# A change to a kernel

A Trainium2 kernel in raw Bass. Each change is traced through the code before it is run; then its result is given, and at the end why.

## The inputs

From the reference program:

~~~python
kernel_name = 'mk_rec_standalone_d1_rec_r8_d56f49'
~~~

The reference program's inputs, by name, type and shape:

~~~text
r_feature_vals: float32 [1024, 39]
r_feature_ids: int32 [1024, 39]
L0_rec_emb: float32 [125000, 16]
L0_rec_bias_emb: float32 [125000, 1]
L0_rec_cin_W0: float32 [200, 1521]
L0_rec_cin_b0: float32 [200]
L0_rec_cin_W1: float32 [200, 3900]
L0_rec_cin_b1: float32 [200]
L0_rec_cin_W2: float32 [200, 3900]
L0_rec_cin_b2: float32 [200]
L0_rec_dnn_W0: float32 [400, 624]
L0_rec_dnn_b0: float32 [400]
L0_rec_dnn_W1: float32 [400, 400]
L0_rec_dnn_b1: float32 [400]
L0_rec_fc_W: float32 [1, 800]
L0_rec_fc_b: float32 [1]
~~~

## The kernel

This version passes the check below. Parts that the changes do not touch are left out, as marked.

~~~python
from contextlib import ExitStack
import concourse.bass as bass
from concourse import mybir
P = 128
BATCH = 1024
FIELDS = 39
DIM = 16
VOCAB = 125000
EMB_COLS = DIM + 1
OUTS = 200
HID = 100
DNN = 400
TILES = BATCH // P
CHUNKS = TILES * DIM
SHIFTS = FIELDS // 2 + 1
PAIRS = SHIFTS * FIELDS
K_LAYER = [PAIRS, HID * FIELDS, HID * FIELDS]
KT = [-(-(k + 1) // P) for k in K_LAYER]
COL0 = [2 * OUTS * sum(KT[:n]) for n in range(3)]
QUARTER = 32
H_QUARTER = HID // 4
Q_COLS = QUARTER * KT[1]
GROUP = 4
DENSE_K = [FIELDS * DIM, DNN]
# ... lines 25 to 30 stand in the diff
ALU = mybir.AluOpType
ACT = mybir.ActivationFunctionType
AX_X = mybir.AxisListType.X
H_MAIN = 96
M_MAIN = 31
M_ALL = 60
XT_COLS = 64
ONE = FIELDS
BLOCK_M = 8
LAST_T = KT[1] - 1
SPARE = 24
L0_ROWS = 3 * FIELDS
L0_SLOTS = KT[0] + 1
ORDER = [("P", 0), ("D", 0), ("D", 1), ("P", 1), ("D", 2), ("D", 3), ("P", 2), ("D", 4), ("D", 5), ("P", 3),
         ("D", 6), ("D", 7), ("P", 4), ("D", 8), ("D", 9), ("P", 5), ("D", 10), ("D", 11)]
LAST = CHUNKS - 1
PRING, DRING, BANKS = 3, 4, 3
def layer_of(kind, g):
    return g // 2 if kind == "P" else 1 + g // 6
def tiles_of(kind, g):
    if kind == "P":
        return range(GROUP * (g % 2), min(GROUP * (g % 2) + GROUP, KT[0] if g < 2 else KT[1]))
    return range(2 * GROUP + GROUP * (g % 6), min(3 * GROUP + GROUP * (g % 6), KT[1]))
def present(i):
    if not isinstance(i, int):
# ... lines 56 to 62 stand in the diff
    first = {-1: 0, 0: 2, CHUNKS - 1: 6 * (CHUNKS - 1) - 2, CHUNKS: 6 * CHUNKS - 6}
    return first.get(i, 6 * i) + k
def d_num(i, d):
    if not isinstance(i, int):
# ... lines 67 to 76 left out
def rec_kernel(nc, x_store, vals, ids, table, w0_ab, w0_ba, w1, w2, d0, d0_b, d1, d1_b, fc_w, fc_b, out):
    with ExitStack() as ctx:
        def sb(name, shape, dt):
            return ctx.enter_context(nc.sbuf_tensor(name, shape, dt))
        def sem(name):
            return ctx.enter_context(nc.semaphore(name))
        W = sb("W", [P, 2 * OUTS * sum(KT)], F32R)
        xrep = sb("xrep", [P, 2, KT[1], P], F32)
        l0x = sb("l0x", [P, L0_SLOTS, P], F32)
        prod_p = sb("prod_p", [P, PRING, GROUP * P], F32)
# ... lines 87 to 90 left out
        raw = sb("raw", [P, FIELDS * EMB_COLS], F32)
        xin = sb("xin", [P, DIM, XT_COLS], F32)
        xt = sb("xt", [P, DIM, 2, QUARTER], F32)
        val = sb("val", [P, TILES * FIELDS], F32)
        idi = sb("idi", [P, TILES * FIELDS], I32)
        idx = sb("idx", [P, FIELDS], I32)
        fbias = sb("fbias", [P, TILES * FIELDS], F32)
        ident = sb("ident", [P, P], F32)
# ... lines 99 to 109 left out
        odd = [None, sb("odd1", [P, 3, OUTS], F32), sb("odd2", [P, 3, OUTS], F32)]
        idf = prod_p[:, 0, 0:TILES * FIELDS]
        neg = prod_p[:, 1, 0:TILES * FIELDS]
# ... lines 113 to 117 left out
        at = COL0[1] + DKT * 2 * DNN
# ... lines 119 to 131 left out
        D_PIECES = [(0, 3, D0_AT), (3, NK, D0_AT + 3 * DNN), (NK, NK + 2, 0), (NK + 2, DKT, 3 * BLOCK_M * P)]
# ... lines 133 to 135 left out
        dense_spent = acc_lo[:].rearrange("p n o -> p (n o)")[:, 0:DNN]
        acc = [ctx.enter_context(nc.psum_tensor(f"acc{n}", [P, 512], F32)) for n in range(3)]
        hrep = [ctx.enter_context(nc.psum_tensor(f"hrep{n + 1}", [P, 4, P], F32)) for n in range(2)]
        prod_d = [ctx.enter_context(nc.psum_tensor(f"prod_d{n}", [P, GROUP * P], F32)) for n in range(BANKS)]
# ... lines 140 to 146 stand in the diff
        dense_in = x_store.rearrange("a b -> (a b)").rearrange("(k r n) -> k r n", k=TILES, n=P)
        s_small = sem("small_loaded")
        s_fc = sem("fc_loaded")
        s_lin = [sem(f"weights_in_rows{n}") for n in range(3)]
        s_w = [sem(f"weights_loaded{n}") for n in range(3)]
        s_pad = sem("pads_set")
        s_wsum = sem("w0_summed")
# ... lines 154 to 160 stand in the diff
        s_idx = sem("idx_copied")
        s_gather = sem("rows_gathered")
# ... lines 163 to 169 stand in the diff
        s_prod_d = sem("d_products")
        s_hi_p = sem("p_high")
        s_hi_d = sem("d_high")
        s_lo_p = sem("p_low")
# ... lines 174 to 202 left out
        def weights(layer):
            return W[:, COL0[layer]:COL0[layer] + KT[layer] * 2 * OUTS].rearrange(
                "p (k two o) -> p k two o", two=2, o=OUTS)
        def raw_weights(layer, a, b):
            if layer == 0:
                return raw0[0][:, a:b, :]
            if a >= ODD:
# ... lines 210 to 254 stand in the diff
                for j in range(3):
                    x = field_rows(c, 0, M_ALL)
                    sp.dma_start(l0x[FIELDS * j:FIELDS * (j + 1), 0, :],
                                 bass.AP(tensor=x.tensor, offset=x.offset, ap=[[P, FIELDS], [1, P]])).then_inc(
                                     s_l0x, 16)
                    x = field_rows(c, KT[0] * j, FIELDS)
                    sp.dma_start(l0x[FIELDS * j:FIELDS * (j + 1), 1:L0_SLOTS, :],
                                 bass.AP(tensor=x.tensor, offset=x.offset,
                                         ap=[[P, FIELDS], [P, KT[0]], [1, P]])).then_inc(s_l0x, 16)
            def load_block(c, buf, e):
                n = min(BLOCK_M, M_MAIN - BLOCK_M * e)
                t0 = BLOCK_M * e
                sp.dma_start(xrep[0:H_MAIN, buf, t0:t0 + n, :].rearrange("p t n -> p (t n)"),
                             field_rows(c, t0, n).partition_broadcast(H_MAIN)).then_inc(s_xblk[e], 16)
                if e < 3:
                    sp.dma_start(xrep[H_MAIN:P, buf, t0:t0 + BLOCK_M, :].rearrange("p t n -> p (t n)"),
# ... lines 271 to 278 stand in the diff
                    waited()
                    load_layer0(i + 2)
                full = 2 in present(i)
                if full:
                    sp.wait_ge(s_prod_d, d_num(i, 7) + 1)
                    waited()
                load_block(i + 1, buf, 1)
                if full:
                    sp.wait_ge(s_prod_d, d_num(i, 9) + 1)
                    waited()
                load_block(i + 1, buf, 2)
                if full:
                    sp.wait_ge(s_prod_p, p_num(i, 5) + 1)
                    waited()
                load_block(i + 1, buf, 0)
                if full:
# ... lines 295 to 327 stand in the diff
            sp.dma_start(dense_bias[:, 0:DNN], d0_b.partition_broadcast(P)).then_inc(s_dbias, 16)
            sp.dma_start(dense_bias[:, DNN:2 * DNN], d1_b.partition_broadcast(P)).then_inc(s_dbias, 16)
            whole, rest = DENSE_K[0] // P, DENSE_K[0] % P
            def load_dense(tile):
                to = dx[tile].rearrange("p (t n) -> p t n", n=P)
# ... lines 333 to 338 stand in the diff
            for a, b, at in D_PIECES[0:2]:
                sp.dma_start(dense_raw(a, b, at), d0[:, a:b, :]).then_inc(s_draw[0], 16)
            sp.wait_ge(s_prod_p, p_num(LAST, 5) + 1)
            sp.wait_ge(s_prod_d, d_num(LAST, 11) + 1)
            for a, b, at in D_PIECES[2:4]:
                sp.dma_start(dense_raw(a, b, at), d1[:, a - NK:b - NK, :]).then_inc(s_draw[1], 16)
            sp.wait_ge(s_prod_p, p_num(CHUNKS, 5) + 1)
            sp.wait_ge(s_prod_d, d_num(CHUNKS, 11) + 1)
# ... lines 347 to 352 left out
        def _(pool):
            def waited():
                pool.sem_inc(s_mark, 1)
            def copy_idx(tile, nth):
                nc.gpsimd.tensor_copy(idx[:], idi[:, bass.ds(tile * FIELDS, FIELDS)]).then_inc(s_idx, 1)
                pool.wait_ge(s_idx, nth)
                waited()
            def gather(m):
                nc.gpsimd.indirect_dma_start(
                    out=raw[:, m * EMB_COLS:(m + 1) * EMB_COLS], out_offset=None, in_=table,
                    in_offset=bass.IndirectOffsetOnAxis(ap=idx[:, m:m + 1], axis=0)).then_inc(s_gather, 16)
            def scale(tile, reuse):
                pool.wait_ge(s_gather, tile * (16 * FIELDS) + 16 * FIELDS)
                waited()
                if reuse:
                    pool.wait_ge(s_xt, tile)
                    waited()
                rows = raw[:].rearrange("p (m d) -> p d m", d=EMB_COLS)
                v = val[:, bass.ds(tile * FIELDS, FIELDS)]
                more = M_ALL - FIELDS
                nc.gpsimd.tensor_tensor(xin[:, :, 0:FIELDS], rows[:, 0:DIM, :],
                                        v.unsqueeze(1).broadcast_to([P, DIM, FIELDS]), ALU.mult).then_inc(s_xin, 1)
                nc.gpsimd.tensor_tensor(xin[:, :, FIELDS:M_ALL], rows[:, 0:DIM, 0:more],
                                        v[:, 0:more].unsqueeze(1).broadcast_to([P, DIM, more]),
                                        ALU.mult).then_inc(s_xin, 1)
                nc.gpsimd.tensor_tensor(fbias[:, bass.ds(tile * FIELDS, FIELDS)], rows[:, DIM, :], v,
                                        ALU.mult).then_inc(s_xin, 1)
                pool.wait_ge(s_xin, 3 * tile + 3)
                waited()
# ... lines 382 to 388 stand in the diff
                elif k == 4:
                    pool.wait_ge(s_hrep[1], i * 2 - 1)
                if some(n - 2):
                    pool.wait_ge(s_lo_p, n - 2)
                a, count = tiles[0], len(tiles)
                to = prod_p[:, p_slot(i, k), 0:count * P].rearrange("p (t n) -> p t n", n=P)
# ... lines 395 to 400 left out
            def low(i, k):
                n, slot, cols = p_num(i, k), p_slot(i, k), len(tiles_of("P", k)) * P
                pool.wait_ge(s_hi_p, n + 1)
                nc.gpsimd.tensor_tensor(xlo_p[:, slot, 0:cols], prod_p[:, slot, 0:cols],
                                        xhi_p[:, slot, 0:cols].bitcast(F32), ALU.subtract).then_inc(s_lo_p, 1)
            def p_groups(i):
                return [g for kind, g in step_order(i) if kind == "P"]
            def step(i, par, ahead, rows=()):
                mine = p_groups(i)
                for at, k in enumerate(mine):
                    for m in rows[at * len(rows) // len(mine):(at + 1) * len(rows) // len(mine)]:
                        gather(m)
                    if at + 1 < len(mine):
                        product(i, par, mine[at + 1])
# ... lines 415 to 448 stand in the diff
            product(CHUNKS, 0, p_groups(CHUNKS)[0])
            step(CHUNKS, 0, None)
            pool.wait_ge(s_lo_p, p_num(CHUNKS, 5) + 1)
            nc.gpsimd.memset(prod_p[:, 0:2, DNN:GROUP * P], 0.0).then_inc(s_dpad, 1)
            def dense_weights_low(n):
                a, b, at = D_PIECES[n]
# ... lines 455 to 467 left out
        def _(pe):
# ... lines 469 to 471 left out
            def multiply(i, kind, g):
                layer, tiles = layer_of(kind, g), tiles_of(kind, g)
                c = i + 1 - layer
                if kind == "P":
                    pe.wait_ge(s_lo_p, p_num(i, g) + 1)
                    slot, hi_ring, lo_ring, done = p_slot(i, g), xhi_p, xlo_p, s_mm_p
                else:
                    pe.wait_ge(s_lo_d, d_num(i, g) + 1)
                    slot, hi_ring, lo_ring, done = d_slot(i, g), xhi_d, xlo_d, s_mm_d
# ... lines 481 to 488 stand in the diff
                    start, end = first and n == 0, last and t == tiles[-1]
                    if layer > 0 and t == LAST_T:
                        mm = pe.matmul(acc[layer][:, 0:2 * OUTS], hi, w, start=start, stop=end,
# ... lines 492 to 494 left out
                mm.then_inc(done, 1)
            def turn(l, c, i):
                pe.wait_ge(s_hbuf[l], c + 1)
                if not isinstance(c, int) or c > 0:
                    pe.wait_ge(s_prod_d, d_num(i, 5 + 6 * l) + 1)
                pe.transpose(hrep[l][:, 0, :], hbuf[l][:], ident[:]).then_inc(s_turn[l], 1)
            def step(i):
                layers = present(i)
                for kind, g in step_order(i):
                    multiply(i, kind, g)
                    if (kind, g) == ("P", 3) and 2 in layers and 0 in layers:
                        turn(0, i + 1, i)
                    if (kind, g) == ("D", 10) and 1 in layers:
                        turn(1, i, i)
                if layers == (0,) or layers == (0, 1):
# ... lines 510 to 517 stand in the diff
            with pe.Fori(2, LAST - 1) as i:
                step(i)
            step(LAST - 1)
            step(LAST)
            step(CHUNKS)
            def dense_first(tile):
                bank, s = acc[tile % 2], tile % 3
# ... lines 525 to 542 left out
            def dense_second(tile):
                bank, s = hrep[tile % 2][:].rearrange("p s n -> p (s n)"), tile % 2
# ... lines 545 to 563 left out
                    dense_turn(tile - 1)
            dense_turn(TILES - 1)
            dense_second(TILES - 2)
# ... lines 567 to 582 stand in the diff
                for to, src in zip(raw0, (lin_ab, lin_ba)):
                    for j in range(3):
                        n = min(KT[0], SHIFTS - KT[0] * j)
                        act.dma_start(to[FIELDS * j:FIELDS * (j + 1), 0:n, :],
# ... lines 587 to 621 stand in the diff
                    n, slot = p_num(i, g), p_slot(i, g)
                    act.wait_ge(s_prod_p, n + 1)
                    if some(n - (PRING - 1)):
                        act.wait_ge(s_mm_p, n - (PRING - 1))
                    nc.scalar.activation(xhi_p[:, slot, 0:cols], prod_p[:, slot, 0:cols], ACT.Copy).then_inc(s_hi_p, 1)
                else:
                    n, slot = d_num(i, g), d_slot(i, g)
                    act.wait_ge(s_prod_d, n + 1)
                    if some(n - (DRING - 1)):
                        act.wait_ge(s_mm_d, n - (DRING - 1))
                    nc.scalar.activation(xhi_d[:, slot, 0:cols], prod_d[d_bank(i, g)][:, 0:cols],
                                         ACT.Copy).then_inc(s_hi_d, 1)
# ... lines 634 to 662 left out
            def step(i):
                layers = present(i)
# ... lines 665 to 670 left out
                for kind, g in step_order(i):
                    if kind == "D":
                        high(i, kind, g)
                    elif g != p_groups[-1]:
# ... lines 675 to 680 stand in the diff
                        spread(1, i - 1, i - 1)
                    if (kind, g) == ("D", 4) and 0 in layers:
                        low_copy(0, i + 1, i)
# ... lines 684 to 705 left out
            def dense_weights_high(n):
                a, b, at = D_PIECES[n]
                act.wait_ge(s_draw[n // 2], 32)
                act.wait_ge(s_mm_p, p_num(LAST, 3) + 1)
                nc.scalar.activation(dense_w[:, a:b, 0, :], dense_raw(a, b, at), ACT.Copy).then_inc(s_dwhi, 1)
            def dense_high(tile):
                act.wait_ge(s_dx[tile], 32)
                if tile >= 3:
                    act.wait_ge(s_da, tile - 2)
# ... lines 715 to 732 stand in the diff
            step(LAST - 1)
            step(LAST)
            step(CHUNKS)
# ... lines 736 to 742 left out
            for tile in range(TILES):
# ... lines 744 to 746 left out
                nc.scalar.activation(dense_h[tile % 2][:, 0:DNN], acc[tile % 2][:, 0:DNN], ACT.Relu).then_inc(s_dh, 1)
                if tile + 3 < TILES:
                    dense_high(tile + 3)
                act.wait_ge(s_dt, tile + 1)
                if tile >= 2:
                    act.wait_ge(s_db, tile - 1)
# ... lines 753 to 786 stand in the diff
                    if layer > 0 and a == ODD:
                        nc.vector.tensor_tensor(lo[64:P, 2, :], hi[64:P, 2, :].bitcast(F32),
                                                hi[64:P, 2, :].bitcast(F32), ALU.subtract)
                        nc.vector.tensor_tensor(lo[0:64, 2, :], src[0:64, 2, :], hi[0:64, 2, :].bitcast(F32),
                                                ALU.subtract)
                        src, hi, lo = src[:, 0:2, :], hi[:, 0:2, :], lo[:, 0:2, :]
                    nc.vector.tensor_tensor(lo, src, hi.bitcast(F32), ALU.subtract).then_inc(s_wlo, 1)
            def product(i, par, d):
                n, layer, tiles = d_num(i, d), layer_of("D", d), tiles_of("D", d)
# ... lines 796 to 802 stand in the diff
                to = prod_d[d_bank(i, d)][:, 0:count * P].rearrange("p (t n) -> p t n", n=P)
                if d % 6 == 5:
                    h = hrep[layer - 1][:, 1:1 + count, :]
# ... lines 806 to 808 left out
                nc.vector.tensor_tensor(to, h, xrep[:, (par + layer - 1) % 2, a:a + count, :],
                                        ALU.mult).then_inc(s_prod_d, 1)
            def low(i, d):
                n, slot, bank = d_num(i, d), d_slot(i, d), prod_d[d_bank(i, d)]
                count = len(tiles_of("D", d))
# ... lines 814 to 821 left out
            def evacuate(layer, c):
# ... lines 823 to 827 left out
                nc.vector.scalar_tensor_tensor(
                    out=spent[:, 0:n], in0=acc[layer][:, o:o + n], scalar=0.0, in1=fcw[:, f:f + n],
                    op0=ALU.max, op1=ALU.mult,
                    accum_out=part[:, bass.ds(c + layer * CHUNKS, 1)]).then_inc(s_dot[layer], 1)
            def d_groups(i):
                return [g for kind, g in step_order(i) if kind == "D"]
            def step(i, par, ahead):
                layers, mine = present(i), d_groups(i)
                for at, d in enumerate(mine):
                    if at + 2 < len(mine):
                        product(i, par, mine[at + 2])
# ... lines 839 to 844 stand in the diff
                        evacuate(0, i + 1)
                    if d == 9 and 1 in layers:
                        evacuate(1, i)
                if layers == (0, 1):
# ... lines 849 to 870 stand in the diff
            evacuate(2, LAST - 1)
            product(CHUNKS, 0, d_groups(CHUNKS)[0])
            product(CHUNKS, 0, d_groups(CHUNKS)[1])
# ... lines 874 to 876 left out
            def dense_first_sum(tile):
                bank = acc[tile % 2][:, 0:DNN]
                dve.wait_ge(s_da, tile + 1)
                nc.vector.tensor_tensor(bank, bank, dense_bias[:, 0:DNN], ALU.add).then_inc(s_dasum, 1)
# ... lines 881 to 884 left out
            def dense_dot(tile):
                bank = hrep[tile % 2][:].rearrange("p s n -> p (s n)")[:, 0:DNN]
# ... lines 887 to 924 left out
        full = np.zeros((tiles * P, rows.shape[1]), np.float32)
# ... lines 926 to 935 left out
        used = H_QUARTER * FIELDS
        full = np.zeros((4, Q_COLS, OUTS), np.float32)
        full[:, :used] = a[f"L0_rec_cin_W{n}"].T.reshape(4, used, OUTS)
        full[0, used] = a[f"L0_rec_cin_b{n}"]
# ... lines 940 to 965 left out
~~~

## The check

Each version is built for the chip and then run in the instruction-level simulator with its race detector on. The run must end, and the outputs must be finite and agree with the reference within bounds. A version can fail by a data race, a semaphore race, a deadlock, NaN or inf, wrong values, a read of memory that it has not written, or a refusal by the build. The simulator fills memory that was never written with NaN and refuses most reads of bytes that still belong to an earlier tile.

## Change 1, to the kernel above

~~~diff
--- before.py
+++ after.py
@@ -25,6 +25,7 @@
 ROWS = [[P] * k for k in KT] + [[min(P, k - t) for t in range(0, k, P)] for k in DENSE_K]
 FIRST, SECOND = 3, 4
 DKT = len(ROWS[FIRST]) + len(ROWS[SECOND])
+EARLY = 4
 F32 = mybir.dt.float32
 F32R = mybir.dt.float32r
 I32 = mybir.dt.int32
@@ -56,7 +57,10 @@
         return (0, 1, 2)
     return tuple(n for n in range(3) if 0 <= i + 1 - n <= LAST)
 def step_order(i):
-    return [g for g in ORDER if layer_of(*g) in present(i)]
+    order = [g for g in ORDER if layer_of(*g) in present(i)]
+    if isinstance(i, int) and i == 0:
+        order.sort(key=lambda g: layer_of(*g))
+    return order
 def p_num(i, k):
     if not isinstance(i, int):
         return i * 6 + k
@@ -140,7 +144,6 @@
         def dram(name, shape):
             return nc.dram_tensor(name, shape, F32, kind="Internal").ap()
         xs = dram("xs", (CHUNKS, M_ALL, P))
-        xe = dram("xe", (CHUNKS, QUARTER, 6, P))
         lin_ab = dram("lin_ab", (KT[0] * P, OUTS))
         lin_ba = dram("lin_ba", (KT[0] * P, OUTS))
         lin = [None, dram("lin1", (HID * FIELDS, OUTS)), dram("lin2", (HID * FIELDS, OUTS))]
@@ -154,7 +157,12 @@
         s_whi = sem("weights_high")
         s_wlo = sem("weights_low")
         s_ident = sem("ident_set")
-        s_one = sem("ones_stored")
+        s_ids_in = sem("ids_loaded")
+        s_xt0 = sem("first_inputs_turned")
+        s_x0 = sem("first_inputs_stored")
+        s_pairs = sem("first_pairs_laid_out")
+        s_pt = sem("first_pairs_turned")
+        s_l0c = sem("first_layer0_inputs")
         s_ids = sem("ids_step")
         s_mark = sem("pool_waited")
         s_mark_sp = sem("sync_waited")
@@ -163,7 +171,7 @@
         s_xin = sem("inputs_scaled")
         s_xt = sem("inputs_turned")
         s_xs = sem("inputs_stored")
-        s_xe = sem("input_extras_stored")
+        s_din = sem("dense_inputs_stored")
         s_l0x = sem("layer0_inputs_loaded")
         s_xblk = [sem(f"input_block{n}_loaded") for n in range(4)]
         s_prod_p = sem("p_products")
@@ -210,45 +218,74 @@
                 return odd[layer][:, a - ODD:b - ODD, :]
             return weights(layer)[:, a:b, 1, :].bitcast(F32)
         ODD = KT[1] - 3
-        PIECES = [[(0, KT[0])]] + 2 * [[(0, 8), (8, 16), (16, ODD), (ODD, KT[1])]]
+        BLOCK_SEM = [32, 32, 32, 64]
+        PIECES = [[(0, KT[0])]] + 2 * [[(8, 16), (0, 8), (16, ODD), (ODD, KT[1])]]
         W_DONE = [1, 5, 9]
         LIN_DMAS = [2, 8, 8]
-        W_DMAS = [7, 17, 17]
+        W_DMAS = [7, 13, 13]
+        W2_AT = {3: 0, 4: 1, 5: 2, 6: 3}
+        W2_NEEDED = {("D", 6): 6, ("P", 4): 7, ("D", 8): 8, ("D", 11): 9}
+        def pairs(c):
+            return xrep[:, 1, :, :].rearrange("p t n -> p (t n)")[
+                :, c * L0_SLOTS * L0_ROWS:(c + 1) * L0_SLOTS * L0_ROWS].rearrange("p (s r) -> p s r", r=L0_ROWS)
+        def rows_of_weights(engine, layer, src):
+            used = H_QUARTER * FIELDS
+            full = used // QUARTER
+            for q in range(4):
+                rows = lin[layer][used * q:used * (q + 1), :]
+                engine.dma_start(rows[0:full * QUARTER, :].rearrange("(t s) o -> s t o", s=QUARTER),
+                                 src[QUARTER * q:QUARTER * (q + 1), 0:full, :]).then_inc(s_lin[layer], 16)
+                engine.dma_start(rows[full * QUARTER:used, :],
+                                 src[QUARTER * q:QUARTER * q + used - full * QUARTER, full, :]).then_inc(
+                                     s_lin[layer], 16)
+        def load_weights(engine, layer, src):
+            engine.wait_ge(s_lin[layer], 16 * LIN_DMAS[layer])
+            to, rest = raw_weights(layer, 0, ODD), odd[layer]
+            rows = lin[layer].rearrange("(h m) o -> h m o", m=FIELDS)
+            s = s_w[layer]
+            engine.dma_start(to[0:H_MAIN, :, :], rows[0:H_MAIN, 0:ODD, :]).then_inc(s, 16)
+            engine.dma_start(rest[0:H_MAIN, 0:2, :], rows[0:H_MAIN, ODD:LAST_T, :]).then_inc(s, 16)
+            for e in range(3):
+                engine.dma_start(to[H_MAIN:P, BLOCK_M * e:BLOCK_M * (e + 1), :],
+                                 rows[QUARTER * e:QUARTER * (e + 1), M_MAIN:FIELDS, :]).then_inc(s, 16)
+            for i in range(4):
+                engine.dma_start(to[H_MAIN + i:P:4, SPARE:ODD, :],
+                                 rows[H_MAIN + i, 0:QUARTER, :].rearrange("(j t) o -> j t o", t=4)).then_inc(s, 16)
+            engine.dma_start(rest[H_MAIN:P - 4, 0, :],
+                             rows[H_MAIN:HID, QUARTER:FIELDS, :].rearrange("i j o -> j i o")).then_inc(s, 16)
+            bias = H_QUARTER * FIELDS
+            engine.dma_start(rest[P - 4:P - 3, 0, :],
+                             src[bias % QUARTER:bias % QUARTER + 1, bias // QUARTER, :]).then_inc(s, 16)
+            engine.dma_start(rest[H_MAIN:P, 1, :], rows[64:H_MAIN, LAST_T, :]).then_inc(s, 16)
+            engine.dma_start(rest[:, 2, :],
+                             rows[0:64, LAST_T, :].unsqueeze(0).broadcast_to([2, 64, OUTS])).then_inc(s, 16)
         @block.sync
         def _(sp):
             def waited():
                 sp.sem_inc(s_mark_sp, 1)
-            sp.dma_start(idi[:], ids.rearrange("(p t) m -> p (t m)", p=P)).then_inc(s_small, 16)
+            sp.dma_start(idi[:], ids.rearrange("(p t) m -> p (t m)", p=P)).then_inc(s_ids_in, 16)
             sp.dma_start(val[:], vals.rearrange("(p t) m -> p (t m)", p=P)).then_inc(s_small, 16)
+            rows_of_weights(sp, 1, w1)
             sp.dma_start(fcw[:], fc_w.partition_broadcast(P)).then_inc(s_fc, 16)
             sp.dma_start(fcb[:], fc_b.partition_broadcast(P)).then_inc(s_fc, 16)
             sp.wait_ge(s_pad, 1)
-            sp.dma_start(xe[:, QUARTER - 4:QUARTER, 4, :],
-                         prod_p[:, 2, :].rearrange("p (r n) -> p r n", n=P)).then_inc(s_one, 16)
+            load_weights(sp, 1, w1)
+            def store_rows(first, at, count, done):
+                for q in range(4):
+                    for j, n in ((0, QUARTER), (1, M_ALL - QUARTER)):
+                        sp.dma_start(
+                            xs[bass.ds(first + at, count), QUARTER * j:QUARTER * j + n,
+                               QUARTER * q:QUARTER * (q + 1)].rearrange("d c b -> c d b"),
+                            xt[QUARTER * q:QUARTER * q + n, at:at + count, j, :]).then_inc(done, 16)
             def store_inputs(tile):
                 sp.wait_ge(s_xt, tile + 1)
                 waited()
-                for q in range(4):
-                    for j, n in ((0, QUARTER), (1, M_ALL - QUARTER)):
-                        sp.dma_start(
-                            xs[bass.ds(tile * DIM, DIM), QUARTER * j:QUARTER * j + n,
-                               QUARTER * q:QUARTER * (q + 1)].rearrange("d c b -> c d b"),
-                            xt[QUARTER * q:QUARTER * q + n, :, j, :]).then_inc(s_xs, 16)
-            def spread_inputs(tile):
+                store_rows(tile * DIM, 0, DIM, s_xs)
+            def store_dense_inputs(tile):
                 sp.wait_ge(s_xs, tile * 128 + 128)
                 waited()
-                to = xe[bass.ds(tile * DIM, DIM), :, :, :]
-                rows = xs[bass.ds(tile * DIM, DIM), :, :]
-                for i in range(4):
-                    sp.dma_start(to[:, i:QUARTER:4, 0:4, :].rearrange("d j t n -> d j (t n)"),
-                                 rows[:, 0:QUARTER, :].rearrange("d (j t) n -> d j (t n)", t=4)).then_inc(s_xe, 16)
-                    sp.dma_start(to[:, i:QUARTER - 4:4, 4, :],
-                                 rows[:, QUARTER:FIELDS, :]).then_inc(s_xe, 16)
-                sp.dma_start(to[:, :, 5, :], rows[:, LAST_T, :].unsqueeze(1).broadcast_to(
-                    [DIM, QUARTER, P])).then_inc(s_xe, 16)
                 sp.dma_start(dense_in[bass.ds(tile, 1), :, :].rearrange("k (d m) n -> (k d) m n", m=FIELDS),
-                             rows[:, 0:FIELDS, :]).then_inc(s_xe, 16)
-            XE_DMAS = 10
+                             xs[bass.ds(tile * DIM, DIM), 0:FIELDS, :]).then_inc(s_din, 16)
             def field_rows(c, at, count):
                 return xs[bass.ds(c, 1), at:at + count, :].rearrange("c m n -> (c m n)")
             def load_layer0(c):
@@ -271,8 +308,16 @@
                                  field_rows(c, M_MAIN, BLOCK_M).partition_broadcast(QUARTER)).then_inc(
                                      s_xblk[e], 16)
                 else:
-                    sp.dma_start(xrep[H_MAIN:P, buf, SPARE:SPARE + 6, :],
-                                 xe[bass.ds(c, 1), :, :, :].squeeze(0)).then_inc(s_xblk[e], 16)
+                    x = field_rows(c, 0, M_ALL)
+                    sp.dma_start(xrep[H_MAIN:P, buf, SPARE:SPARE + 4, :].rearrange("p t n -> p (t n)"),
+                                 bass.AP(tensor=x.tensor, offset=x.offset,
+                                         ap=[[4 * P, 8], [0, 4], [1, 4 * P]])).then_inc(s_xblk[e], 16)
+                    x = field_rows(c, QUARTER, M_ALL - QUARTER)
+                    sp.dma_start(xrep[H_MAIN:P - 4, buf, SPARE + 4, :],
+                                 bass.AP(tensor=x.tensor, offset=x.offset,
+                                         ap=[[P, 7], [0, 4], [1, P]])).then_inc(s_xblk[e], 16)
+                    sp.dma_start(xrep[H_MAIN:P, buf, SPARE + 5, :],
+                                 field_rows(c, LAST_T, 1).partition_broadcast(QUARTER)).then_inc(s_xblk[e], 16)
             def step(i, buf):
                 if not isinstance(i, int) or i + 2 <= LAST:
                     sp.wait_ge(s_prod_p, p_num(i, 1) + 1)
@@ -295,33 +340,30 @@
                     sp.wait_ge(s_prod_d, d_num(i, 11) + 1)
                     waited()
                 load_block(i + 1, buf, 3)
-            store_inputs(0)
-            sp.wait_ge(s_xs, 128)
-            load_layer0(0)
+            sp.wait_ge(s_xt0, 1)
+            store_rows(0, 0, EARLY, s_x0)
+            sp.wait_ge(s_x0, 128)
             sp.wait_ge(s_wlo, W_DONE[0])
-            for e in (1, 2, 0):
+            for e in (1, 2, 0, 3):
                 load_block(0, 0, e)
-            spread_inputs(0)
-            sp.wait_ge(s_prod_p, p_num(-1, 1) + 1)
-            load_layer0(1)
-            sp.wait_ge(s_one, 16)
-            sp.wait_ge(s_xe, 16 * XE_DMAS)
-            load_block(0, 0, 3)
+            sp.wait_ge(s_pt, 4)
             for e in (1, 2, 0, 3):
-                sp.wait_ge(s_xblk[e], 32)
                 load_block(1, 1, e)
             sp.wait_ge(s_prod_p, p_num(0, 1) + 1)
             load_layer0(2)
+            load_weights(sp, 2, w2)
+            sp.wait_ge(s_xt, 1)
+            store_rows(0, EARLY, DIM - EARLY, s_xs)
+            store_dense_inputs(0)
+            for e in range(4):
+                sp.wait_ge(s_xblk[e], BLOCK_SEM[e])
             step(1, 0)
             with sp.Fori(0, TILES - 1) as k:
                 for j in range(DIM):
-                    if j == 9:
+                    if j == 10:
                         store_inputs(k + 1)
-                    if j == 10:
-                        spread_inputs(k + 1)
-                    if j == 12:
-                        sp.wait_ge(s_xe, (k + 2) * (16 * XE_DMAS))
-                        waited()
+                    if j == 11:
+                        store_dense_inputs(k + 1)
                     step(k * DIM + (j + 2), (j + 1) % 2)
             for i in range(2 + DIM * (TILES - 1), LAST):
                 step(i, (i + 1) % 2)
@@ -333,6 +375,7 @@
                 sp.dma_start(to[:, 0:whole, :],
                              dense_in[tile, 0:whole * P, :].rearrange("(t p) n -> p t n", p=P)).then_inc(s_dx[tile], 16)
                 sp.dma_start(to[0:rest, whole, :], dense_in[tile, whole * P:DENSE_K[0], :]).then_inc(s_dx[tile], 16)
+            sp.wait_ge(s_din, 16 * TILES)
             load_dense(0)
             load_dense(1)
             sp.wait_ge(s_prod_d, d_num(LAST, 9) + 1)
@@ -382,7 +425,10 @@
             def product(i, par, k):
                 n, layer, tiles = p_num(i, k), layer_of("P", k), tiles_of("P", k)
                 if k == 0:
-                    pool.wait_ge(s_l0x, (i + 2) * 96)
+                    if isinstance(i, int) and i < 1:
+                        pool.wait_ge(s_l0c, (i + 2) * 2)
+                    else:
+                        pool.wait_ge(s_l0x, i * 96)
                 elif k == 2:
                     pool.wait_ge(s_hrep[0], (i + 1) * 2 - 1)
                     pool.wait_ge(s_xblk[0], (i + 1) * 32)
@@ -415,34 +461,36 @@
                     elif ahead is not None:
                         product(i + 1, 1 - par, ahead)
                     low(i, k)
-            FREE_AT = 7
+            FREE_AT = 8
+            COUNTS = [2] * 5 + [3] * 9 + [2]
+            BEFORE = sum(COUNTS[0:DIM - 1 - FREE_AT])
             def gathers(j):
-                for m in range(FIELDS):
-                    if m * (DIM - 1) // FIELDS == (j - FREE_AT - 1) % DIM:
+                n = (j - FREE_AT - 1) % DIM
+                if j != FREE_AT:
+                    for m in range(sum(COUNTS[0:n]), sum(COUNTS[0:n + 1])):
                         gather(m)
             nc.gpsimd.memset(ident[:], 0.0).then_inc(s_ident, 1)
             pool.wait_ge(s_ident, 1)
             nc.gpsimd.affine_select(out=ident[:], in_=ident[:], compare_op=ALU.not_equal, fill=1.0, base=0,
                                     pattern=[[-1, P]], channel_multiplier=1).then_inc(s_ident, 1)
             pool.wait_ge(s_ids, 4)
-            copy_idx(0, 1)
             for m in range(FIELDS):
                 gather(m)
-            pool.wait_ge(s_pad, 1)
-            scale(0, False)
-            copy_idx(1, 2)
+            pool.wait_ge(s_ids, 8)
+            pool.wait_ge(s_gather, 16 * FIELDS)
+            copy_idx(1, 1)
+            pool.wait_ge(s_xin, 3)
+            gather(0)
             product(-1, 1, 0)
             step(-1, 1, 0)
-            pool.wait_ge(s_one, 16)
-            early = [m for m in range(FIELDS) if m * (DIM - 1) // FIELDS < DIM - 1 - FREE_AT]
-            step(0, 0, 0, early[0:12])
-            step(1, 1, 0, early[12:])
+            step(0, 0, 0, range(1, 10))
+            step(1, 1, 0, range(10, BEFORE))
             with pool.Fori(0, TILES - 1) as k:
                 for j in range(DIM):
                     gathers(j)
                     if j == FREE_AT:
                         scale(k + 1, True)
-                        copy_idx((k + 2) % TILES, k + 3)
+                        copy_idx((k + 2) % TILES, k + 2)
                     step(k * DIM + (j + 2), j % 2, 0)
             for i in range(2 + DIM * (TILES - 1), CHUNKS):
                 step(i, i % 2, p_groups(i + 1)[0] if i < LAST else None)
@@ -481,8 +529,10 @@
                 first, last = (kind, g) in (("P", 0), ("D", 0), ("D", 6)), (kind, g) in (("P", 1), ("P", 3), ("D", 11))
                 if first and some(c):
                     pe.wait_ge((s_hbuf[0], s_hbuf[1], s_dot[2])[layer], c)
-                if first and isinstance(i, int) and c == 0:
+                if first and layer < 2 and isinstance(i, int) and c == 0:
                     pe.wait_ge(s_wlo, W_DONE[layer])
+                if layer == 2 and isinstance(i, int) and i == 1 and (kind, g) in W2_NEEDED:
+                    pe.wait_ge(s_wlo, W2_NEEDED[(kind, g)])
                 for n, t in enumerate(tiles):
                     w = W[:, COL0[layer] + t * 2 * OUTS:COL0[layer] + (t + 1) * 2 * OUTS]
                     hi, lo = hi_ring[:, slot, n * P:(n + 1) * P], lo_ring[:, slot, n * P:(n + 1) * P]
@@ -510,8 +560,16 @@
                     turn(0, i + 1, i)
                 if layers == (0, 1):
                     turn(1, i, i)
+            def first_inputs(c, banks):
+                pe.wait_ge(s_pairs, 2 * c + 2)
+                for n in range(L0_SLOTS):
+                    t = pe.transpose(banks[n // 4][0:L0_ROWS, n % 4 * P:(n % 4 + 1) * P], pairs(c)[:, n, :], ident[:])
+                    if n % 4 == 3:
+                        t.then_inc(s_pt, 1)
             pe.wait_ge(s_ident, 2)
             pe.wait_ge(s_pad, 1)
+            first_inputs(0, (prod_d[0], prod_d[1]))
+            first_inputs(1, (prod_d[2], acc[2]))
             step(-1)
             step(0)
             step(1)
@@ -567,16 +625,6 @@
             dense_second(TILES - 1)
         @block.scalar
         def _(act):
-            def rows_of_weights(layer, src):
-                used = H_QUARTER * FIELDS
-                full = used // QUARTER
-                for q in range(4):
-                    rows = lin[layer][used * q:used * (q + 1), :]
-                    act.dma_start(rows[0:full * QUARTER, :].rearrange("(t s) o -> s t o", s=QUARTER),
-                                  src[QUARTER * q:QUARTER * (q + 1), 0:full, :]).then_inc(s_lin[layer], 16)
-                    act.dma_start(rows[full * QUARTER:used, :],
-                                  src[QUARTER * q:QUARTER * q + used - full * QUARTER, full, :]).then_inc(
-                                      s_lin[layer], 16)
             def load_layer0_weights():
                 act.wait_ge(s_lin[0], 16 * LIN_DMAS[0])
                 act.wait_ge(s_pad, 1)
@@ -587,35 +635,13 @@
                                       src[KT[0] * FIELDS * j:KT[0] * FIELDS * j + n * FIELDS, :].rearrange(
                                           "(t a) o -> a t o", a=FIELDS)).then_inc(s_w[0], 16)
                 act.dma_start(raw0[0][L0_ROWS:L0_ROWS + 1, 0, :], lin_ab[PAIRS:PAIRS + 1, :]).then_inc(s_w[0], 16)
-            def load_weights(layer, src):
-                act.wait_ge(s_lin[layer], 16 * LIN_DMAS[layer])
-                to, rest = raw_weights(layer, 0, ODD), odd[layer]
-                rows = lin[layer].rearrange("(h m) o -> h m o", m=FIELDS)
-                s = s_w[layer]
-                act.dma_start(to[0:H_MAIN, :, :], rows[0:H_MAIN, 0:ODD, :]).then_inc(s, 16)
-                act.dma_start(rest[0:H_MAIN, 0:2, :], rows[0:H_MAIN, ODD:LAST_T, :]).then_inc(s, 16)
-                for e in range(3):
-                    act.dma_start(to[H_MAIN:P, BLOCK_M * e:BLOCK_M * (e + 1), :],
-                                  rows[QUARTER * e:QUARTER * (e + 1), M_MAIN:FIELDS, :]).then_inc(s, 16)
-                for i in range(4):
-                    act.dma_start(to[H_MAIN + i:P:4, SPARE:ODD, :],
-                                  rows[H_MAIN + i, 0:QUARTER, :].rearrange("(j t) o -> j t o", t=4)).then_inc(s, 16)
-                    act.dma_start(rest[H_MAIN + i:P - 4:4, 0, :],
-                                  rows[H_MAIN + i, QUARTER:FIELDS, :]).then_inc(s, 16)
-                bias = H_QUARTER * FIELDS
-                act.dma_start(rest[P - 4:P - 3, 0, :],
-                              src[bias % QUARTER:bias % QUARTER + 1, bias // QUARTER, :]).then_inc(s, 16)
-                act.dma_start(rest[H_MAIN:P, 1, :], rows[64:H_MAIN, LAST_T, :]).then_inc(s, 16)
-                for half in range(2):
-                    act.dma_start(rest[64 * half:64 * half + 64, 2, :], rows[0:64, LAST_T, :]).then_inc(s, 16)
-            def split_weights(layer):
+            def split_weights(layer, n):
+                a, b = PIECES[layer][n]
                 if layer == 0:
                     act.wait_ge(s_wsum, 1)
                 else:
                     act.wait_ge(s_w[layer], 16 * W_DMAS[layer])
-                for a, b in PIECES[layer]:
-                    nc.scalar.activation(weights(layer)[:, a:b, 0, :], raw_weights(layer, a, b),
-                                         ACT.Copy).then_inc(s_whi, 1)
+                nc.scalar.activation(weights(layer)[:, a:b, 0, :], raw_weights(layer, a, b), ACT.Copy).then_inc(s_whi, 1)
             def high(i, kind, g):
                 cols = len(tiles_of(kind, g)) * P
                 if kind == "P":
@@ -675,6 +701,10 @@
                         high(i, kind, g + 1)
                     elif 1 in layers and 2 in present(i + 1) and present(i + 1) != (2,):
                         high(i + 1, kind, 0 if 0 in present(i + 1) else 2)
+                    elif layers == (0,):
+                        high(i + 1, kind, 0)
+                    if isinstance(i, int) and i == 1 and kind == "D" and g in W2_AT:
+                        split_weights(2, W2_AT[g])
                     if (kind, g) == ("D", 2) and 1 in layers and not (isinstance(i, int) and i < 2):
                         low_copy(2, i - 2, i - 1)
                     if (kind, g) == ("D", 3) and 1 in layers and inner:
@@ -715,18 +745,14 @@
                 nc.scalar.activation(dx_hi[tile % 3], dx[tile], ACT.Copy).then_inc(s_dxhi, 1)
             act.dma_start(lin_ab.rearrange("(t p) o -> p t o", p=P), w0_ab).then_inc(s_lin[0], 16)
             act.dma_start(lin_ba.rearrange("(t p) o -> p t o", p=P), w0_ba).then_inc(s_lin[0], 16)
-            rows_of_weights(1, w1)
             load_layer0_weights()
-            load_weights(1, w1)
-            rows_of_weights(2, w2)
-            split_weights(0)
-            load_weights(2, w2)
+            split_weights(0, 0)
+            for n in range(len(PIECES[1])):
+                split_weights(1, n)
+            rows_of_weights(act, 2, w2)
             high(-1, "P", 0)
             step(-1)
-            split_weights(1)
-            high(0, "P", 0)
             step(0)
-            split_weights(2)
             step(1)
             with act.Fori(2, LAST - 1) as i:
                 step(i)
@@ -753,34 +779,66 @@
                 nc.scalar.activation(dh_hi[tile % 2], prod_d[tile % 2][:], ACT.Copy).then_inc(s_dhhi, 1)
         @block.vector
         def _(dve):
-            dve.wait_ge(s_small, 32)
-            nc.vector.tensor_copy(idf, idi[:]).then_inc(s_ids, 1)
-            dve.wait_ge(s_ids, 1)
-            nc.vector.tensor_scalar(neg, idf, 0.0, float(VOCAB), ALU.is_lt, ALU.mult).then_inc(s_ids, 1)
-            dve.wait_ge(s_ids, 2)
-            nc.vector.tensor_tensor(idf, idf, neg, ALU.add).then_inc(s_ids, 1)
-            dve.wait_ge(s_ids, 3)
-            nc.vector.tensor_scalar(idi[:], idf, 0.0, float(VOCAB - 1), ALU.max, ALU.min).then_inc(s_ids, 1)
+            def table_rows(cols, to, nth):
+                f, n = idf[:, cols], neg[:, cols]
+                nc.vector.tensor_copy(f, idi[:, cols]).then_inc(s_ids, 1)
+                dve.wait_ge(s_ids, nth + 1)
+                nc.vector.tensor_scalar(n, f, 0.0, float(VOCAB), ALU.is_lt, ALU.mult).then_inc(s_ids, 1)
+                dve.wait_ge(s_ids, nth + 2)
+                nc.vector.tensor_tensor(f, f, n, ALU.add).then_inc(s_ids, 1)
+                dve.wait_ge(s_ids, nth + 3)
+                nc.vector.tensor_scalar(to, f, 0.0, float(VOCAB - 1), ALU.max, ALU.min).then_inc(s_ids, 1)
+            dve.wait_ge(s_ids_in, 16)
+            table_rows(slice(0, FIELDS), idx[:], 0)
+            table_rows(slice(FIELDS, TILES * FIELDS), idi[:, FIELDS:TILES * FIELDS], 4)
             for n in range(2):
                 nc.vector.memset(raw0[n], 0.0)
             for layer in (1, 2):
                 nc.vector.memset(odd[layer][H_MAIN:P, 0, :], 0.0)
             for buf in range(2):
-                nc.vector.memset(xrep[H_MAIN:P, buf, LAST_T, :], 1.0)
-            assert 2 * KT[0] * OUTS <= LAST_T * P
+                for t in (SPARE + 4, LAST_T):
+                    nc.vector.memset(xrep[H_MAIN:P, buf, t, :], 1.0)
+            assert 2 * KT[0] * OUTS <= (SPARE + 4) * P
             for l in range(2):
                 nc.vector.memset(hrep[l][H_MAIN:P, 1, :], 1.0)
             nc.vector.memset(l0x[H_MAIN:P, :, :], 1.0)
-            nc.vector.memset(xin[:, :, M_ALL:XT_COLS], 0.0)
-            nc.vector.memset(prod_p[:, 2, :], 1.0).then_inc(s_pad, 1)
-            def turn_inputs(tile, reuse):
+            nc.vector.memset(xin[:, :, M_ALL:XT_COLS], 0.0).then_inc(s_pad, 1)
+            def first_scale():
+                dve.wait_ge(s_small, 16)
+                dve.wait_ge(s_gather, 16 * FIELDS)
+                rows = raw[:].rearrange("p (m d) -> p d m", d=EMB_COLS)
+                v, more = val[:, 0:FIELDS], M_ALL - FIELDS
+                nc.vector.tensor_tensor(xin[:, :, 0:FIELDS], rows[:, 0:DIM, :],
+                                        v.unsqueeze(1).broadcast_to([P, DIM, FIELDS]), ALU.mult).then_inc(s_xin, 1)
+                nc.vector.tensor_tensor(xin[:, :, FIELDS:M_ALL], rows[:, 0:DIM, 0:more],
+                                        v[:, 0:more].unsqueeze(1).broadcast_to([P, DIM, more]),
+                                        ALU.mult).then_inc(s_xin, 1)
+                nc.vector.tensor_tensor(fbias[:, 0:FIELDS], rows[:, DIM, :], v, ALU.mult).then_inc(s_xin, 1)
+            def turn(a, b, done):
+                nc.vector.transpose(xt[:, a:b, :, :].rearrange("p d j s -> p (d j) s"),
+                                    xin[:, a:b, :].rearrange("p d (j s) -> p (d j) s", s=QUARTER)).then_inc(done, 1)
+            def turn_inputs(tile):
                 dve.wait_ge(s_xin, tile * 3 + 3)
-                if reuse:
-                    dve.wait_ge(s_xs, tile * 128)
-                nc.vector.transpose(xt[:].rearrange("p d j s -> p (d j) s"),
-                                    xin[:].rearrange("p d (j s) -> p (d j) s", s=QUARTER)).then_inc(s_xt, 1)
-            def split_weights(layer):
-                for n, (a, b) in enumerate(PIECES[layer]):
+                dve.wait_ge(s_xs, tile * 128)
+                turn(0, DIM, s_xt)
+            def lay_out_pairs(c):
+                to = pairs(c).rearrange("p s (j a) -> p s j a", a=FIELDS)
+                x = xin[:, c, 0:M_ALL]
+                nc.vector.tensor_copy(to[:, 0, :, :], x[:, 0:FIELDS].unsqueeze(1).broadcast_to(
+                    [P, 3, FIELDS])).then_inc(s_pairs, 1)
+                nc.vector.tensor_copy(to[:, 1:L0_SLOTS, :, :], bass.AP(
+                    tensor=x.tensor, offset=x.offset,
+                    ap=[x.ap[0], [1, KT[0]], [KT[0], 3], [1, FIELDS]])).then_inc(s_pairs, 1)
+            def first_layer0(c, banks):
+                if c > 0:
+                    dve.wait_ge(s_prod_p, 2 * c)
+                for n, bank in enumerate(banks):
+                    dve.wait_ge(s_pt, 2 * c + n + 1)
+                    nc.vector.tensor_copy(l0x[0:L0_ROWS, 4 * n:4 * n + 4, :].rearrange("p s n -> p (s n)"),
+                                          bank[0:L0_ROWS, :]).then_inc(s_l0c, 1)
+            def split_weights(layer, pieces):
+                for n in pieces:
+                    a, b = PIECES[layer][n]
                     done = W_DONE[layer] - len(PIECES[layer]) + n + 1
                     dve.wait_ge(s_whi, done)
                     src, hi, lo = raw_weights(layer, a, b), weights(layer)[:, a:b, 0, :], weights(layer)[:, a:b, 1, :]
@@ -796,7 +854,7 @@
                 if d % 6 == 0:
                     dve.wait_ge(s_hrep[layer - 1], (i + 2 - layer) * 2)
                 if d in (0, 2, 4):
-                    dve.wait_ge(s_xblk[1 + d // 2], (i + 1) * 32)
+                    dve.wait_ge(s_xblk[1 + d // 2], (i + 1) * BLOCK_SEM[1 + d // 2])
                 if some(n - (BANKS - 1)):
                     dve.wait_ge(s_lo_d, n - (BANKS - 1))
                 a, count = tiles[0], len(tiles)
@@ -839,6 +897,8 @@
                     elif at + 2 - len(mine) < len(ahead):
                         product(i + 1, 1 - par, ahead[at + 2 - len(mine)])
                     low(i, d)
+                    if isinstance(i, int) and i == 1 and d in W2_AT:
+                        split_weights(2, [W2_AT[d]])
                     if d == 3 and 1 in layers and not (isinstance(i, int) and i < 2):
                         evacuate(2, i - 2)
                     if d == 5 and 0 in layers:
@@ -849,22 +909,28 @@
                     evacuate(1, i)
             dve.wait_ge(s_w[0], 16 * W_DMAS[0])
             nc.vector.tensor_tensor(raw0[0], raw0[0], raw0[1], ALU.add).then_inc(s_wsum, 1)
-            split_weights(0)
-            turn_inputs(0, False)
+            split_weights(0, [0])
+            split_weights(1, range(len(PIECES[1])))
+            first_scale()
+            dve.wait_ge(s_xin, 2)
+            lay_out_pairs(0)
+            turn(0, EARLY, s_xt0)
+            lay_out_pairs(1)
+            first_layer0(0, (prod_d[0], prod_d[1]))
+            turn(EARLY, DIM, s_xt)
+            first_layer0(1, (prod_d[2], acc[2]))
             dve.wait_ge(s_fc, 32)
             evacuate(0, 0)
-            split_weights(1)
             product(0, 0, 0)
             product(0, 0, 1)
             step(0, 0, [])
-            split_weights(2)
             product(1, 1, 0)
             product(1, 1, 1)
             step(1, 1, [0, 1])
             with dve.Fori(0, TILES - 1) as k:
                 for j in range(DIM):
-                    if j == 8:
-                        turn_inputs(k + 1, True)
+                    if j == 9:
+                        turn_inputs(k + 1)
                     step(k * DIM + (j + 2), j % 2, [0, 1])
             for i in range(2 + DIM * (TILES - 1), CHUNKS):
                 step(i, i % 2, d_groups(i + 1)[0:2] if i < LAST else [])
~~~

### Trace

1. Hunks in order.
 - EARLY = 4 is added.
 - `step_order(0)` is sorted by layer.
 - `xe` is dropped.
 - Semaphores `s_ids_in`, `s_xt0`, `s_x0`, `s_pairs`, `s_pt`, `s_l0c`, `s_din` are added; `s_one`, `s_xe` go.
 - BLOCK_SEM, reordered PIECES, W_DMAS 13, W2_AT, W2_NEEDED and `pairs` (in `xrep` buffer 1) are added.
 - Weight loading moves to the sync queue.
 - `load_block` e = 3 becomes three DMAs from `xs`.
 - The sync prologue is rewritten, and loop stores move to j 10/11.
 - Pool: `s_l0x` count, FREE_AT 8, COUNTS, prologue.
 - PE: layer-2 weight waits, transposes of pairs into `prod_d[0..2]` and `acc[2]`.
 - ACT: weight splits move.
 - DVE: index split, memset of ones at t = 28, first scale, pairs, `l0x` copies.

2. Constants: SHIFTS 20, PAIRS 780, KT = 7, 31, 31, L0_SLOTS 8, L0_ROWS 117. `pairs(c)` takes 936 floats; two take 1872 of 3968 in buffer 1, below the ones at t = 28 (3584) and t = 30. `2 * KT[0] * OUTS` = 2800, under 3584. The definition of `raw0` is left out; `split_weights(0, [0])` runs earlier on DVE than `lay_out_pairs`.

3. `step_order(0)`: it becomes P0, P1, D0, D1, D2, D3, P2, D4, D5, P3. Each kind keeps its order, so `p_num(0, k)` = 2 + k still holds. ACT runs `high` of P2 at P1; its product needs `s_hrep[0]` 1, work belonging to step -1, and `s_xblk[0]`, loaded without a wait on step 0. No cycle shows.

4. Layer-1 weights: DMAs are 1 + 1 + 3 + 4 + 1 + 1 + 1 + 1 = 13, matching W_DMAS. The reshaped source `"i j o -> j i o"` is [7, 4, 200] against 28 partitions, placing (j, i) at 96 + 4j + i, as the removed strided loop did. Whether the builder accepts unequal shapes of equal element order is not settled by printed lines; the Trainium skill does not say.

5. Layer-2 weights: pieces end at `s_wlo` 6 (8..16), 7 (0..8), 8 (16..28), 9 (28..31). D6/D7 need 8..16, P4/P5 0..8, D8..D10 16..28, D11 28..31. W2_NEEDED maps exactly these, in ORDER. ACT and DVE split at D3..D6 of step 1; the DMAs depend on Pool's `product(0, 0, 1)` and ACT's earlier `rows_of_weights`. That ordering closes.

6. Is any `l0x` read premature? Pool waits 2 then 4 on `s_l0c`; each `first_layer0` adds 2. The second waits `s_prod_p` 2, both products of step -1. Pool issues `product(-1, 1, 1)` before `product(0, 0, 0)`, so no cycle. For i = 1 the wait is 96, the six DMAs of `load_layer0(2)`, whose issue waits for `s_prod_p` 4.

7. PSUM: 4 transposes of [128, 117] fill 512 columns of one bank, and `s_pt` rises at n = 3 and 7, four in total. DVE copies a bank only after its count, while PE is on a different bank. Layer 2's write to `acc[2]` starts behind `s_lo_d`, long after the copy.

8. First inputs: `idx` comes from DVE, with Pool waiting `s_ids` 4. Pool waits 8 and all 39 gathers before `copy_idx(1, 1)`, then `s_xin` 3 before `gather(0)` overwrites `raw`, after DVE's reads. The xin pad memset reaches the transpose through `s_pad` to SP, `s_w`, ACT and `s_whi`. COUNTS sum 10 + 27 + 2 = 39; BEFORE covers seven entries, 16 gathers, and `gather(0)`, 1..9, 10..15 supply them.

9. `xs`: `s_x0` 128 is eight DMAs of chunks 0..3, enough for blocks 0..2 and layer-0 chunks 2 and 3. Chunks 4..15 use `s_xs`, and `store_dense_inputs(0)` waits 128 before step 1. DVE's later overwrite of `xt` waits only `s_xs`, but SP waited `s_x0` before issuing that group, so it is ordered. In the loop, tile k + 1 is waited at j = 11, before `store_dense_inputs` reads it there and `load_layer0` at j = 12.

10. `load_block` counts: e = 0..2 add 32 per block, e = 3 adds 16 + 3 × 16 = 64, matching BLOCK_SEM. The consumers are `pool.wait_ge(s_xblk[0], (i + 1) * 32)` and `dve.wait_ge(s_xblk[1 + d // 2], (i + 1) * BLOCK_SEM[1 + d // 2])`.

11. Do those thresholds still identify one block? The removed line is `sp.wait_ge(s_xblk[e], 32)` immediately before `load_block(1, 1, e)`. Now SP issues `load_block(0, 0, e)` for all e, waits `s_pt` 4, and issues `load_block(1, 1, e)` on the same four semaphores. `s_pt` 4 comes from PE's transposes of pairs, which wait on `s_pairs` from DVE; neither depends on block 0 landing. So no edge orders block 0's completion before block 1's increments.

12. By hand for e = 1: block 0 owes 32 from two DMAs, block 1 another 32. `product(0, 0, 0)` on DVE waits for 32. If one DMA of block 0 adds 16 and one of block 1 adds 16, the wait passes with part of `xrep[:, 0, 8:16, :]` unwritten by this load. The Trainium skill's DMA page says two DMAs in flight on one semaphore do this, and that queue order does not order completion.

13. Does a later line close it? `sp.wait_ge(s_xblk[e], BLOCK_SEM[e])` now stands after the block 1 issues, so it cannot, and it is itself ambiguous. Pool's i = 0 wait on `s_xblk[0]` and DVE's on e = 2, 3 have the same fault. From block 2 on, `step(1)` waits for `d_num(1, 7)` or similar first, and those products follow full block-1 waits, so the steady state is sound.

14. Ranking: the certain structural fault is `s_xblk`, where increments of two loads can meet the i = 0 wait. The data could also be read early, but the race on the semaphore's increments comes first, as it exists at the wait itself. The shape question in step 4 is unproved. Forecast: a semaphore race, unless the checker treats one queue's DMAs as finishing in order.

Verdict before the run: it fails with a semaphore race (chance of passing: 25 in 100).

### Result

The version failed with a semaphore race.

~~~text
SemaphoreRace: Pool (I-2020) waits for semaphore $129 input_block0_loaded >= 32, which can be met by SP (I-94) (incremented it to 16), SP (I-95) (incremented it to 32) and also by SP (I-105) (incremented it to 48), SP (I-106) (incremented it to 64): on hardware the wait may pass after either.
~~~

## Trying a fix

Steps 11 to 13 found this fault. SP I-94 and I-95 are the block 0 pair on input_block0_loaded, I-105 and I-106 the block 1 pair. Pool's wait for 32 is the i = 0 one. SP must again wait for each block 0 before issuing block 1.

~~~diff
--- before.py
+++ after.py
@@ -349,4 +349,5 @@
             sp.wait_ge(s_pt, 4)
             for e in (1, 2, 0, 3):
+                sp.wait_ge(s_xblk[e], BLOCK_SEM[e])
                 load_block(1, 1, e)
             sp.wait_ge(s_prod_p, p_num(0, 1) + 1)
@@ -356,6 +357,4 @@
             store_rows(0, EARLY, DIM - EARLY, s_xs)
             store_dense_inputs(0)
-            for e in range(4):
-                sp.wait_ge(s_xblk[e], BLOCK_SEM[e])
             step(1, 0)
             with sp.Fori(0, TILES - 1) as k:
~~~

The wait moves in front of each block 1 load, with 32, 32, 32 and 64 for e = 0 to 3, so every block 1 increment follows all those of block 0. SP waits only for DMAs that it has already issued, so no cycle arises. Block 2 still follows products of step 1 that waited for block 1. The remaining risk is a second fault in the rewritten prologue or a left-out line that this race hid. Chance of passing: 83 in 100.

The patched version stopped with an error in the simulator.

~~~text
ValueError: Out of bounds access - some indices were bigger than the bounds check: 124999. The first is 967085 as a uint32, in I-2724.
~~~

### A second try, on top of the first

The first try's race is no longer reported; a second fault now shows. An indirect access used index 967085 above 124999, so an id was not clamped. The change's `table_rows(slice(0, FIELDS), idx[:], 0)` puts tile 0's clamped rows only in `idx`; the other call clamps `idi` from column FIELDS on. `idi[:, 0:FIELDS]` keeps raw ids. At k = 6, `copy_idx((k + 2) % TILES, k + 2)` copies tile 0, and `gathers(j)` for j = 9 to 15 issues 16 spare gathers with it, very likely I-2724. Earlier k copy tiles 2 to 7, which are clamped. The repair must clamp `idi`'s first columns as well. `idf` still holds the needed values between the two calls, so one more DVE instruction serves without altering the counts or the wrapped tile number.

~~~diff
--- before.py
+++ after.py
@@ -790,4 +790,5 @@
             dve.wait_ge(s_ids_in, 16)
             table_rows(slice(0, FIELDS), idx[:], 0)
+            nc.vector.tensor_scalar(idi[:, 0:FIELDS], idf[:, 0:FIELDS], 0.0, float(VOCAB - 1), ALU.max, ALU.min)
             table_rows(slice(FIELDS, TILES * FIELDS), idi[:, FIELDS:TILES * FIELDS], 4)
             for n in range(2):
~~~

Tile 0's columns of `idi` become valid rows before DVE raises `s_ids` to 8, which Pool awaits before any `copy_idx`. The wait for 3 covers the new instruction's input, and its target's only earlier reader raised `s_ids` to 1. No count changes. The new write has no increment of its own and relies on DVE order, as the memsets before `s_pad` do. Left-out dense code may hide a fault not yet reached. Chance of passing: 85 in 100.

The patched version passed the check.

The run shows neither the race nor the out-of-range index, and the patched version was not run on a chip. It confirms the two tries together. The added clamp was the last try's only new line. The patch cures both faults. The first try said that every block 1 increment follows all those of block 0; that holds for each semaphore by itself, since block 1's load for e = 1 does not wait for block 0's for e = 3. It gives up the overlap of each block 0 load with the block 1 load of the same e. The unused tile 0 gathers at k = 6 stay; not issuing them there was another place to mend.

## Why change 1 failed

A wait for a count names one load only if the next load's increments are ordered after the wait or after the increments it counted. The printed race message shows this, and the Trainium skill's DMA page agrees: two DMAs in flight can fill each other's count, and queue order does not order completion. Before the change, SP's removed wait for 32 before each block 1 load gave that order. On a chip Pool could multiply `xrep` bytes not yet landed (not run).

The second fault's rule: where the bounds check raises an error, as here, a gather whose rows are never used still needs indices in bounds. Before the change, the DVE clamp wrote all of `idi[:]`, which also covered the wrapped read of tile 0.

The trace in hindsight. The forecast was right for the reported race. Step 11 decided it, step 12 worked the case on e = 1 and DVE, and step 13 named the Pool wait that was reported. The counts hold when recounted: 2 × 16 = 32 per block for e = 0 to 2, 16 + 3 × 16 = 64 for e = 3, 13 weight DMAs, 39 gathers, 16 before the loop.

Step 1 is loose: layer 0's weight loads and `rows_of_weights(act, 2, w2)` stay on ACT. Step 8 counts the gathers but, like every other step, does not follow the wrapped tile number at k = 6 to the columns of `idi` that the change leaves unclamped.

Step 4 left open whether the builder takes the `"i j o -> j i o"` source. The version reached the race check, so the build took it. Steps 2 and 13 rest partly on left-out lines, the definition of `raw0` and of `d_num`.

To carry over. When a prologue is reordered and successive DMA loads share a counting semaphore on which a wait asks for one load's count, check that the issuing queue still waits for the earlier load's full count before issuing the next. A wait on some other semaphore does not replace it unless that semaphore depends on the load having landed. When a write to a buffer is narrowed or redirected, follow every later reader of it, wrapped loop indices and unused prefetches included.
